# A change to a kernel

A Trainium2 kernel in raw Bass. Each change is traced through the code before it is run; then its result is given, and at the end why.

## The inputs

From the reference program:

~~~python
kernel_name = 'mk_hybrid_d1_jaxref_r8_bd9ab5'
~~~

The reference program's inputs, by name, type and shape:

~~~text
L0_attn_a_x: float32 [4, 1024, 256]
L0_attn_a_lora_start_indices: int32 [4]
L0_attn_a_Wq: float32 [256, 256]
L0_attn_a_Aq: float32 [4, 16, 256]
L0_attn_a_Bq: float32 [4, 256, 16]
L0_attn_a_Wk: float32 [256, 256]
L0_attn_a_Ak: float32 [4, 16, 256]
L0_attn_a_Bk: float32 [4, 256, 16]
L0_attn_a_Wv: float32 [256, 256]
L0_attn_a_Av: float32 [4, 16, 256]
L0_attn_a_Bv: float32 [4, 256, 16]
L0_attn_a_Wo: float32 [256, 256]
L0_attn_a_Ao: float32 [4, 16, 256]
L0_attn_a_Bo: float32 [4, 256, 16]
L0_attn_b_w_in: float32 [256, 1288]
L0_attn_b_conv_w: float32 [768, 4]
L0_attn_b_conv_b: float32 [768]
L0_attn_b_dt_bias: float32 [8]
L0_attn_b_A_log: float32 [8]
L0_attn_b_D: float32 [8]
L0_attn_b_norm_w: float32 [512]
L0_attn_b_w_out: float32 [512, 256]
L0_ffn_Wr: float32 [256, 4]
L0_ffn_br: float32 [4]
L0_ffn_Wg: float32 [4, 256, 1024]
L0_ffn_Wu: float32 [4, 256, 1024]
L0_ffn_Wd: float32 [4, 1024, 256]
~~~

## The kernel

This version passes the check below. Parts that the changes do not touch are left out, as marked.

~~~python
from contextlib import ExitStack
import numpy as np
import concourse.bass as bass
from concourse import mybir
F32 = mybir.dt.float32
F32R = mybir.dt.float32r
BF16 = mybir.dt.bfloat16
I32 = mybir.dt.int32
U32 = mybir.dt.uint32
ALU = mybir.AluOpType
ACT = mybir.ActivationFunctionType
AX = mybir.AxisListType.X
P = 128
BATCH, SEQ, D = 4, 1024, 256
DT = D // P
T = SEQ // P
NT = BATCH * T
HEADS, DH = 16, 16
GROUP = 4
GROUPS = HEADS // GROUP
ADAPTERS, RANK = 4, 16
EXPERTS, FF = 4, 1024
SLOTS = NT + EXPERTS - 1
# ... lines 24 to 28 left out
class Semaphores:
    def __init__(self, nc, ctx):
        self.nc, self.ctx, self.held = nc, ctx, {}
    def __call__(self, name):
        if name not in self.held:
            self.held[name] = self.ctx.enter_context(self.nc.semaphore(name))
# ... lines 35 to 59 left out
def attention(nc, X, C, A):
    HALF = T // 2
    UNITS = BATCH * GROUPS
    BUFS = 5
    RING = 7
    BANKS = 4
# ... lines 66 to 71 left out
    NC = len(CHUNKS)
    TOTAL = 2 * UNITS * NC
# ... lines 74 to 81 left out
    def issued_after(N):
        return CUTS[N + 1]
# ... lines 84 to 87 left out
    def cut(at):
        whole = int(at)
        return min(TOTAL, 2 * NC * whole + sum(x <= at - whole for x in chunk_at) // 2 * 2)
    CUTS = [cut(1 + LEAD)] + [cut(1 + U + LEAD + core_at[n]) for U in range(UNITS) for n in range(CORE)]
    def max_piece_after(p):
        N = next(N for N in range(-1, UNITS * CORE) if issued_after(N) >= (p + 1) * NC)
        return N + 2
    MAX_AT = {}
    for p in range(2, 2 * UNITS):
        MAX_AT.setdefault(max_piece_after(p), []).append(p)
    LORA_AT, XT_AT, OUT_AT, QK_AT, V_AT, LORA_O_AT = (1, 4, 9), (6, 7, 12, 13), (15, 17, 19, 21), (2, 8, 14, 20), (2, 8, 14, 20), 11
    def pieces_after(U, n):
        b, s = U // GROUPS, U % GROUPS
        found = [("max", p) for p in MAX_AT.get(U * CORE + n, [])]
        if s == 0 and b + 1 < BATCH and n in LORA_AT:
            found.append(("lora", b + 1, LORA_AT.index(n)))
        if s == 0 and b + 1 < BATCH and n in XT_AT:
            found.append(("xt", b + 1, XT_AT.index(n)))
        if s == 0 and b >= 1 and n in OUT_AT:
            found.append(("out", b - 1, OUT_AT.index(n)))
        if s % 2 == 1 and b + 1 < BATCH and n in QK_AT:
            found.append(("qk", 2 * b + 2 + s // 2, QK_AT.index(n)))
        if s == 2 and b + 1 < BATCH and n in V_AT:
            found.append(("v", b + 1, V_AT.index(n)))
# ... lines 112 to 114 left out
    EARLY = ([("lora", 0, m) for m in range(2)] + [("xt", 0, i) for i in range(4)] + [("qk", 0, i) for i in range(4)] +
             [("lora", 0, m) for m in (2, 3)] + [("v", 0, i) for i in range(4)])
    AMID = {9: ("qk", 1, 0), 17: ("qk", 1, 1), 25: ("qk", 1, 2), 29: ("max", 0), 33: ("qk", 1, 3), 55: ("max", 1)}
    LATE = [("out", BATCH - 1, i) for i in range(4)]
    entries = list(EARLY)
    for k in range(CUTS[0]):
        entries.append(("chunk", k))
        if k in AMID:
            entries.append(AMID[k])
    for U in range(UNITS):
        for n in range(CORE):
            N = U * CORE + n
            entries += [("chunk", k) for k in range(issued_after(N - 1), issued_after(N))]
            entries += pieces_after(U, n)
    entries += LATE
    BANK = {e: i % BANKS for i, e in enumerate(entries)}
    BY_DVE = [e for e in entries if e[0] in ("lora", "out")]
    BY_ACT = [e for e in entries if e[0] in ("xt", "qk", "v", "max")]
    PIECES = [e for e in entries if e[0] != "chunk"]
# ... lines 134 to 139 left out
    BEFORE = {e: entries[i - BANKS] for i, e in enumerate(entries) if i >= BANKS}
    assert len(BANK) == len(entries)
    with ExitStack() as held, ExitStack() as ctx:
        sems = Semaphores(nc, held)
        def sb(name, shape, dt=F32):
            return ctx.enter_context(nc.sbuf_tensor("a_" + name, shape, dt))
        def sem(name):
            return sems("a_" + name)
        ps_e = ctx.enter_context(nc.psum_tensor("a_ps_e", [P, HEAD_BANKS, 512], F32))
        ps_m = ctx.enter_context(nc.psum_tensor("a_ps_m", [P, BANKS, 512], F32))
        ps_a = ctx.enter_context(nc.psum_tensor("a_ps_a", [P, 512], F32))
# ... lines 151 to 161 left out
        a_cat = sb("a_cat", [64, 4, D])
        low_and_less = sb("low_and_less", [P, 4, D])
        a_sel = low_and_less[0:64]
        w_t = sb("w_t", [P, 4, DT, D])
        b_t = sb("b_t", [64, 4, D])
        w_eff = sb("w_eff", [P, DT, 4, D])
# ... lines 168 to 174 left out
        xn = sb("xn", [P, HALF, D])
# ... lines 176 to 178 left out
        high = sb("high", [P, 2, 512])
        low = sb("low", [P, 2, 512])
        q_st = sb("q_st", [P, BUFS, SEQ], F32R)
        k_st = sb("k_st", [P, BUFS, SEQ], F32R)
        vals = sb("vals", [P, 2, T, (HEADS + 1) * 17])
        peak = sb("peak", [P, 2, 2, T, 2])
        less = sb("less", [P, 2, 2 * T])
        less_t = low_and_less[64:64 + 2 * T, 0].rearrange("p (a q) -> p a q", a=2)
        stats = C["stats"]
        scr = [nc.dram_tensor(f"a_scr_{n}", (2, HEADS // 2, 4, DH, SEQ), F32, kind="Internal").ap() for n in "qk"]
        sums_d = nc.dram_tensor("a_sums", (2, 2, 2, GROUP, 512), F32, kind="Internal").ap()
        inverse_d = nc.dram_tensor("a_inverse", (2, 2, 2 * GROUP, 512), F32, kind="Internal").ap()
# ... lines 191 to 201 left out
        pair_in = [C["sems"](f"rows_pair{i}") for i in range(BUFS)]
        rows_in = [C["sems"](f"rows_top{i}") for i in range(BUFS)]
        score_ps, chunk_max, less_ready = sem("score_ps"), sem("chunk_max"), sem("less_ready")
# ... lines 205 to 214 left out
        def parts(blk, i):
            if blk == 0 and i >= 2:
                return first_high[:, i % 2], first_low[:, i % 2]
            return high[:, i % 2], low[:, i % 2]
        def keep(eng, blk, i):
            eng.wait_ge(low_ready, 4 * blk + i + 1)
            n, half = i % 2, i // 2
            to = scr[n][blk % 2, :, :, :, half * 512:(half + 1) * 512]
            hi, lo = parts(blk, i)
            for c, part in enumerate(((hi, hi, None, lo), (hi, lo, None, hi))[n]):
                if part is not None:
                    eng.dma_start(to[:, c], part).then_inc(scr_out[i % 2], 16)
        block = ctx.enter_context(nc.Block())
        @block.sync
        def _(sp):
            x = A["x"]
            for m, name in enumerate("qkvo"):
                sp.dma_start(w_nat[:, m], A["W" + name].rearrange("(t p) d -> p t d", p=P)).then_inc(w_in, 16)
# ... lines 233 to 235 left out
            for m, name in enumerate("qkvo"):
                for t in range(2):
                    sp.dma_start(b_nat[:, m, t], A["B" + name][:, t * P:(t + 1) * P, :].rearrange("e p r -> p e r")
                                 ).then_inc(b_in, 16)
            sp.wait_ge(scr_ready, 2)
            for n in range(2):
                for par in range(2):
                    for half in range(2):
                        sp.dma_start(scr[n][par, :, 2, :, half * 512:(half + 1) * 512],
                                     high[:, n]).then_inc(scr_filled, 16)
# ... lines 246 to 251 left out
            def put_rows(p):
                sp.wait_ge(piece_act, ACT_NO["max", p] + 1)
                for r in range(2):
                    sp.dma_start(q_st[64 * r + 32:64 * r + 33, p % BUFS, :].bitcast(F32), less_t[r * T:(r + 1) * T, p % 2, :]).then_inc(rows_in[p % BUFS], 16)
            def collect(U, c):
                sp.wait_ge(acc_sb, 2 * U + c + 1)
                b, g = U // GROUPS, U % GROUPS
# ... lines 259 to 270 left out
                sp.dma_start(sums[:, c], sums_d[B % 2, c].rearrange("a u (k q) -> (a u k) q", q=32)
                             ).then_inc(sums_in[c], 16)
            def store_inverse(B, c):
                sp.wait_ge(inverted, 2 * B + c + 1)
                sp.dma_start(inverse_d[B % 2, c].rearrange("u (k q) -> (u k) q", q=32), sums[:, c]
                             ).then_inc(inverse_out[c], 16)
            def spread_inverse(B, c):
                sp.wait_ge(inverse_out[c], 16 * (B + 1))
                if B >= 1:
                    sp.wait_ge(normed, 2 * B - 1 + c)
                sp.dma_start(den[:, c], inverse_d[B % 2, c].unsqueeze(1).to_broadcast([2 * GROUP, DH, 512])
                             ).then_inc(den_in[c], 16)
            for i in range(4):
                swap(0, i)
            for i in (0, 2):
                keep(sp, 0, i)
            sp.wait_ge(pair_in[0], 32)
            for b in range(1, BATCH):
                sp.dma_start(X[:, b * T:(b + 1) * T], x[:, b * T:(b + 1) * T]).then_inc(x_in[b], 16)
            for i in range(3):
                swap(1, i)
            keep(sp, 1, 0)
            put_rows(0)
            swap(1, 3)
            for i in (1, 2):
                keep(sp, 1, i)
            put_rows(1)
            keep(sp, 1, 3)
            for U in range(UNITS):
                b, g = U // GROUPS, U % GROUPS
                more = b + 1 < BATCH
                for n in range(CORE):
                    for p in MAX_AT.get(U * CORE + n, []):
                        put_rows(p)
                    if U >= 1 and n == 2:
                        collect(U - 1, 1)
                    if U >= 2 and U % 2 == 0 and n == 4:
                        gather_sums(U - 1, 1)
                    if U >= 2 and U % 2 == 0 and n == 8:
                        store_inverse(U // 2 - 1, 1)
                    if U >= 2 and U % 2 == 0 and n == 10:
                        spread_inverse(U // 2 - 1, 1)
                    if g % 2 == 1 and more and n in (3, 9, 15, 21):
# ... lines 314 to 321 stand in the diff
                        gather_sums(U, 0)
                    if n == 18 and U % 2 == 1:
                        store_inverse(U // 2, 0)
                    if n == 20 and U % 2 == 1:
                        spread_inverse(U // 2, 0)
            collect(UNITS - 1, 1)
            gather_sums(UNITS - 1, 1)
            store_inverse(UNITS // 2 - 1, 1)
            spread_inverse(UNITS // 2 - 1, 1)
            sp.wait_ge(normed, UNITS)
        @block.vector
        def _(dve):
            step = Steps(dve, dve_step)
            step(nc.vector.memset(causal[:, 0:512 - P], 0.0))
            step(nc.vector.tensor_copy(causal[:, 512 - P:], C["neg"][:, 0]))
            dve.wait_ge(tables_in, 16 * 5)
            step(nc.vector.tensor_copy(starts[:], starts_i[:]))
            step(nc.vector.memset(picked[:], 0.0))
            for b in range(BATCH):
                step(nc.vector.tensor_scalar(picked[:, 0, 0:ADAPTERS], starts[:], float(b), None, ALU.is_le))
                step(nc.vector.tensor_reduce(picked[:, 1, 0:1], picked[:, 0, 0:ADAPTERS], AX, ALU.add))
                step(nc.vector.tensor_scalar(picked[:, 2, 0:1], picked[:, 1, 0:1], -1.0, 0.0, ALU.add, ALU.max))
                step(nc.vector.tensor_scalar(picked[:, 3, b:b + 1], picked[:, 2, 0:1], C["adapter"][0:64, :], None,
                                             ALU.is_equal))
            dve.sem_inc(picked_ready, 1)
            def row_moments(b, t):
                if t == 0:
                    dve.wait_ge(x_in[b], 32 if b == 0 else 16)
                step(nc.vector.bn_stats(stats[:, b * T + t], X[:, b * T + t]), wait=False)
            def moments(b):
                dve.wait_ge(dve_step, step.n)
                for t in range(b * T, (b + 1) * T):
                    step(nc.vector.bn_aggr(mean_var[:, t], stats[:, t]), wait=t + 1 == (b + 1) * T)
                nc.vector.tensor_scalar(var_eps[:, b * T:(b + 1) * T], mean_var[:, b * T:(b + 1) * T, 1], LN_EPS, None,
                                        ALU.add).then_inc(var_ready, 1)
            def norm(b, t):
                if t == 0:
                    dve.wait_ge(rstd_ready, b + 1)
                if t == 0 and b >= 1:
                    dve.wait_ge(piece_ps, PIECE_NO["xt", b - 1, 3] + 1)
                if t == HALF:
                    dve.wait_ge(piece_ps, PIECE_NO["xt", b, 1] + 1)
                nc.vector.tensor_scalar(xn[:, t % HALF], X[:, b * T + t], mean_var[:, b * T + t, 0:1],
                                        rstd[:, b * T + t:b * T + t + 1], ALU.subtract, ALU.mult).then_inc(xn_ready, 1)
            def merge(b, m):
# ... lines 367 to 370 left out
                nc.vector.tensor_tensor(w_eff[:, :, m, :], w_t[:, m], ps_m[:, BANK[e]].rearrange("p (t o) -> p t o", t=DT),
                                        ALU.add).then_inc(piece_dve, 1)
            def add_out(b, i):
# ... lines 374 to 376 left out
                nc.vector.tensor_tensor(to, to, ps_m[:, BANK[e]].rearrange("p (t d) -> p t d", t=2), ALU.add
                                        ).then_inc(piece_dve, 1)
            def maxima(k0, k1):
                for k in range(k0, k1):
                    p, (i, c, r) = k // NC, CHUNKS[k % NC]
                    bank, w = BANK["chunk", k], width(k)
                    dve.wait_ge(score_ps, k + 1)
                    if c == i // HALF:
                        nc.vector.tensor_tensor_reduce(ps_m[:, bank, 0:w], ps_m[:, bank, 0:w], causal[:, 512 - w:], 1.0,
                                                       MASKED, ALU.add, ALU.max, peak[:, p % 2, r, i, c:c + 1]
                                                       ).then_inc(chunk_max, 1)
                    else:
                        nc.vector.tensor_reduce(peak[:, p % 2, r, i, c:c + 1], ps_m[:, bank, 0:w], AX, ALU.max
                                                ).then_inc(chunk_max, 1)
                    if k % NC == NC - 1:
                        fold(p)
            def fold(p):
                at = peak[:, p % 2]
                dve.wait_ge(chunk_max, (p + 1) * NC)
# ... lines 396 to 398 left out
                nc.vector.tensor_scalar(less[:, p % 2].rearrange("p (r t) -> p r t", r=2), at[:, :, :, 0], -1.0, None,
# ... lines 400 to 433 left out
            for U in range(UNITS):
                b, g = U // GROUPS, U % GROUPS
                more = b + 1 < BATCH
                for n in range(CORE):
                    N = U * CORE + n
                    maxima(issued_after(N - 1), issued_after(N))
                    if g == 0 and more and n in LORA_AT:
                        merge(b + 1, LORA_AT.index(n))
                    if g == 2 and b >= 1 and n == LORA_O_AT:
                        merge(b, 3)
                    if g == 0 and b >= 1 and n in OUT_AT:
                        add_out(b - 1, OUT_AT.index(n))
                    if g == 0 and more and n in (2, 3, 8, 10):
                        t = 2 * (2, 3, 8, 10).index(n)
# ... lines 448 to 457 left out
            invert(UNITS // 2 - 1, 1)
# ... lines 459 to 462 left out
        def _(pool):
            nc.gpsimd.memset(high[:, 0], 0.0).then_inc(scr_ready, 1)
            nc.gpsimd.memset(high[:, 1], 1.0).then_inc(scr_ready, 1)
# ... lines 466 to 469 left out
            def select(b, m):
                if b >= 1:
                    pool.wait_ge(piece_ps, PIECE_NO["lora", b - 1, m] + 1)
                nc.gpsimd.tensor_tensor(a_sel[:, m], a_cat[:, m], picked[:, 3, b:b + 1].to_broadcast([64, D]), ALU.mult
# ... lines 474 to 488 left out
                hi, lo = parts(blk, i)
                nc.gpsimd.tensor_tensor(lo, raw[:, i], hi, ALU.subtract).then_inc(low_ready, 1)
            def load(p):
                blk = p // 4
                for k in range(2):
                    pool.wait_ge(scr_out[k], 96 * (blk + 1))
                if p == 0:
                    pool.wait_ge(scr_filled, 16 * 8)
                if p >= BUFS:
                    pool.wait_ge(shifted_ps, ((p - BUFS) // 2 + 1) * 2 * CORE)
                for n, to in enumerate((q_st, k_st)):
                    pool.dma_start(to[:, p % BUFS, :],
                                   scr[n][blk % 2, 2 * (p % 4):2 * (p % 4) + 2].rearrange("h c d q -> (h c d) q")
                                   ).then_inc(pair_in[p % BUFS], 16)
            def mask(U, n):
                M = U * CORE + n
                pool.wait_ge(exp_done, 2 * M + 2)
                q0 = begin(n // 2)
                tile = probs[:, M % RING, :, q0:q0 + P]
                nc.gpsimd.affine_select(tile, tile, [[0, 2], [1, P]], ALU.is_ge, 0.0, base=0, channel_multiplier=-1
                                        ).then_inc(masked, 1)
            def scale(B, c):
                pool.wait_ge(den_in[c], 16 * (B + 1))
                pool.wait_ge(out_in[c], 64 * (2 * B + 2))
                k = B % 2
                nc.gpsimd.tensor_tensor(out_t[:, k, c * 512:(c + 1) * 512], out_t[:, k, c * 512:(c + 1) * 512], den[:, c],
                                        ALU.mult).then_inc(normed, 1)
            inverse_std(0)
            pool.wait_ge(picked_ready, 1)
            for m in range(4):
                select(0, m)
            for i in range(4):
                remainder(0, i)
            for p in range(4):
                load(p)
            pool.wait_ge(rope_in, 16)
            for m in range(3):
                select(1, m)
            for i in range(4):
                for part in range(3):
                    rotate(1, i, part)
                if i >= 1:
                    remainder(1, i - 1)
# ... lines 532 to 539 stand in the diff
                for n in range(CORE):
                    if DIAG[n // 2]:
                        mask(U, n)
                    if g % 2 == 1 and more and n in ROPE_AT:
                        i, part = ROPE_AT[n]
                        if part < 3:
                            rotate(2 * b + 2 + g // 2, i, part)
                        else:
                            remainder(2 * b + 2 + g // 2, i)
                    if g % 2 == 0 and U >= 2 and (U - 1) // GROUPS + 1 < BATCH and n in ROPE_THEN:
                        blk, (i, part) = (U - 1) // GROUPS * 2 + 2 + (U - 1) % GROUPS // 2, ROPE_THEN[n]
                        if part < 3:
                            rotate(blk, i, part)
                        else:
                            remainder(blk, i)
                    if n == 0 and U >= 1 and U + 1 < UNITS:
                        load(2 * (U + 1) + 1)
                    if n == 14 and U + 2 < UNITS:
                        load(2 * (U + 2))
                    if g == 1 and b + 2 < BATCH and n == 22:
                        inverse_std(b + 2)
                    if g == 3 and b + 2 < BATCH and n in (10, 11, 12):
                        select(b + 2, n - 10)
                    if g == 2 and b >= 1 and n == 8:
                        select(b, 3)
                    if U % 2 == 1 and n == 23:
                        scale(U // 2, 0)
                    if U >= 2 and U % 2 == 0 and n == 13:
                        scale(U // 2 - 1, 1)
            scale(UNITS // 2 - 1, 1)
        @block.scalar
        def _(act):
            def evacuate(e):
                act.wait_ge(piece_ps, PIECE_NO[e] + 1)
                what, k, i = e[0], e[1], e[-1]
                bank = ps_m[:, BANK[e]]
                if what == "xt":
                    if k >= 1 and i == 0:
                        act.wait_ge(piece_ps, max(PIECE_NO["qk", 2 * k - 1, 3], PIECE_NO["v", k - 1, 3]) + 1)
                    nc.scalar.copy(x_t[:, i % 2, i // 2 * 512:i // 2 * 512 + 512], bank).then_inc(piece_act, 1)
                elif what == "qk":
                    if k >= 1:
                        act.wait_ge(low_ready, 4 * (k - 1) + i + 1)
                    nc.scalar.copy(raw[:, i], bank).then_inc(piece_act, 1)
                elif what == "v":
                    if k >= 2 and i == 0:
                        act.wait_ge(pv_done, (k - 1) * GROUPS * NS)
# ... lines 587 to 590 left out
                else:
                    if k >= 2:
                        act.wait_ge(rows_in[(k - 2) % BUFS], 32 * ((k - 2) // BUFS + 1))
# ... lines 594 to 607 left out
            def exponential(U, n):
                N = U * CORE + n
                if N >= RING:
                    act.wait_ge(pv_done, (N - RING) // 2 + 1)
                q0 = begin(n // 2)
                for r in range(2):
                    act.wait_ge(shifted_ps, 2 * N + r + 1)
                    nc.scalar.activation(probs[:, N % RING, r, q0:], ps_e[:, (2 * N + r) % HEAD_BANKS, q0:], ACT.Exp,
                                         scale=DH ** -0.5).then_inc(exp_done, 1)
            act.dma_start(starts_i[:], A["starts"].rearrange("(a n) -> a n", a=1).to_broadcast([64, ADAPTERS])
                          ).then_inc(tables_in, 16)
            for m, name in enumerate("qkvo"):
                act.dma_start(a_cat[:, m], A["A" + name].rearrange("e r d -> (e r) d")).then_inc(tables_in, 16)
            for m in range(4):
                act.wait_ge(wt_ps, m + 1)
                nc.scalar.copy(w_t[:, m], ps_e[:, m % HEAD_BANKS, :].rearrange("p (t d) -> p t d", t=DT)).then_inc(wt_sb, 1)
            act.dma_start(rope[:], A["rope"]).then_inc(rope_in, 16)
            for m in range(4):
                act.wait_ge(wt_ps, 5 + m)
                nc.scalar.copy(b_t[:, m], ps_e[0:64, (4 + m) % HEAD_BANKS, 0:D]).then_inc(wt_sb, 1)
            for e in EARLY:
                if e == ("v", 0, 0):
                    for i in range(4):
                        round_high(0, i)
                    for i in (1, 3):
                        keep(act, 0, i)
                if e in ACT_NO:
                    evacuate(e)
            for k in range(CUTS[0]):
                if k in AMID:
                    evacuate(AMID[k])
                if k in (25, 33, 41, 49):
                    round_high(1, (25, 33, 41, 49).index(k))
            for U in range(UNITS):
                b, g = U // GROUPS, U % GROUPS
                more = b + 1 < BATCH
                for n in range(CORE):
                    exponential(U, n)
                    for e in pieces_after(U, n):
                        if e in ACT_NO:
                            evacuate(e)
                    if U >= 1 and n == 2:
                        take_sums(U - 1, 1)
                    if n == 10:
# ... lines 652 to 658 stand in the diff
        def _(pe):
            ident = C["ident"]
            pe.wait_ge(w_in, 16 * 4)
            for m in range(4):
                if m >= HEAD_BANKS:
                    pe.wait_ge(wt_sb, m - HEAD_BANKS + 1)
                for d in range(DT):
                    for o in range(2):
                        last = nc.tensor.transpose(ps_e[:, m % HEAD_BANKS, d * D + o * P:d * D + o * P + P],
                                                   w_nat[:, m, o, d * P:(d + 1) * P], ident)
                last.then_inc(wt_ps, 1)
            pe.wait_ge(b_in, 16 * 8)
            for m in range(4):
                pe.wait_ge(wt_sb, 4 + m - HEAD_BANKS + 1)
                for o in range(2):
                    last = nc.tensor.transpose(ps_e[0:64, (4 + m) % HEAD_BANKS, o * P:(o + 1) * P],
                                               b_nat[:, m, o].rearrange("p e r -> p (e r)"), ident)
                last.then_inc(wt_ps, 1)
            def bank_of(e):
                if e in BEFORE:
                    old = BEFORE[e]
                    if old[0] == "chunk":
                        pe.wait_ge(chunk_max, old[1] + 1)
                    elif old in ACT_NO:
                        pe.wait_ge(piece_act, ACT_NO[old] + 1)
                    else:
                        pe.wait_ge(piece_dve, DVE_NO[old] + 1)
                return ps_m[:, BANK[e]]
            def low_rank(b, m):
                bank = bank_of(("lora", b, m))
                pe.wait_ge(selected, SELECT_NO[b, m] + 1)
                if b == 0:
                    pe.wait_ge(wt_sb, 5 + m)
                for d in range(DT):
                    last = nc.tensor.matmul(bank[:, d * D:(d + 1) * D], a_sel[:, m, d * P:(d + 1) * P], b_t[:, m],
                                            start=(d == 0), stop=(d == DT - 1), skip_group_check=True)
                last.then_inc(piece_ps, 1)
            def turn_x(b, i):
                bank = bank_of(("xt", b, i))
                d, half = i % 2, i // 2
                pe.wait_ge(xn_ready, b * T + half * HALF + HALF)
                for t in range(HALF):
                    last = nc.tensor.transpose(bank[:, t * P:(t + 1) * P], xn[:, t, d * P:(d + 1) * P], ident)
                last.then_inc(piece_ps, 1)
# ... lines 703 to 711 left out
            def values(b, i):
# ... lines 713 to 715 left out
                for t in range(2):
                    for d in range(DT):
                        last = nc.tensor.matmul(bank[:, t * D:(t + 1) * D], x_t[:, d, (2 * i + t) * P:(2 * i + t + 1) * P],
                                                w_eff[:, d, 2], start=(d == 0), stop=(d == DT - 1))
                last.then_inc(piece_ps, 1)
            def project_out(b, i):
# ... lines 722 to 724 left out
                for t in range(2):
                    for d in range(DT):
                        last = nc.tensor.matmul(bank[:, t * D:(t + 1) * D],
# ... lines 728 to 730 left out
            def turn_less(p):
                bank = bank_of(("max", p))
                pe.wait_ge(less_ready, p + 1)
                nc.tensor.transpose(bank[0:2 * T, 0:P], less[:, p % 2], ident).then_inc(piece_ps, 1)
# ... lines 735 to 739 left out
                elif e[0] == "qk":
                    project(e[1], e[2])
                elif e[0] == "v":
                    values(e[1], e[2])
                elif e[0] == "out":
                    project_out(e[1], e[2])
                else:
                    turn_less(e[1])
            def scores(k):
                p, (i, c, _) = k // NC, CHUNKS[k % NC]
                banks = [bank_of(("chunk", k + r)) for r in range(2)]
                if k % NC == 0:
                    pe.wait_ge(pair_in[p % BUFS], 32 * (p // BUFS + 1))
                w = width(k)
                for r in range(2):
                    nc.tensor.matmul(banks[r][:, 0:w], q_st[rows(r), p % BUFS, i * P:(i + 1) * P],
                                     k_st[rows(r), p % BUFS, 512 * c:512 * c + w], start=True, stop=True
                                     ).then_inc(score_ps, 1)
            def shifted(U, n):
                N, p = U * CORE + n, 2 * U + n % 2
                c, j = STEPS[n // 2]
                q0 = begin(n // 2)
                if n < 2:
                    pe.wait_ge(rows_in[p % BUFS], 32 * (p // BUFS + 1))
                if N >= 1:
                    pe.wait_ge(exp_done, max(2 * N + 2 - HEAD_BANKS, 1))
                for r in range(2):
                    nc.tensor.matmul(ps_e[:, (2 * N + r) % HEAD_BANKS, q0:], k_st[rows(r), p % BUFS, j * P:(j + 1) * P],
                                     q_st[rows(r), p % BUFS, 512 * c + q0:512 * (c + 1)], start=True, stop=True
                                     ).then_inc(shifted_ps, 1)
            def weigh(U, m):
                c, j = STEPS[m]
                b, g = U // GROUPS, U % GROUPS
                pe.wait_ge(exp_done, 2 * (U * CORE + 2 * m + 2))
                pe.wait_ge(masked, 2 * (U * sum(DIAG) + sum(DIAG[:m + 1])))
                if m == 0 and g == 0:
                    pe.wait_ge(piece_act, ACT_NO["v", b, 3] + 1)
                if j == 0 and (U, m) != (0, 0):
                    pe.wait_ge(acc_sb, 2 * U + c)
                q0 = begin(m)
                for u in range(GROUP):
                    h = g * GROUP + u
                    last = nc.tensor.matmul(ps_a[32 * u:32 * u + 32, q0:], vals[:, b % 2, j, 17 * h:17 * h + 32],
# ... lines 783 to 788 stand in the diff
                scores(k)
                if k + 1 in AMID:
                    piece(AMID[k + 1])
            for U in range(UNITS):
                for n in range(CORE):
                    N = U * CORE + n
                    shifted(U, n)
                    for k in range(issued_after(N - 1), issued_after(N), 2):
                        scores(k)
                    for e in pieces_after(U, n):
# ... lines 799 to 804 stand in the diff
                piece(e)
        ctx.close()
        sems.clear("a_")
def routed_ffn(nc, X, C, F, name):
    FT = FF // P
    HALVES = 2
    PER = NT // HALVES
    XE = 4
    MARKS = 3
    with ExitStack() as held, ExitStack() as ctx:
        sems = Semaphores(nc, held)
        def sb(n, shape, dt=F32):
            return ctx.enter_context(nc.sbuf_tensor(name + n, shape, dt))
        def sem(n):
            return sems(name + n)
        ps_g = ctx.enter_context(nc.psum_tensor(name + "ps_g", [P, 2, 512], F32))
        ps_u = ctx.enter_context(nc.psum_tensor(name + "ps_u", [P, 2, 512], F32))
        ps_h = ctx.enter_context(nc.psum_tensor(name + "ps_h", [P, 2, 512], F32))
        ps_x = ctx.enter_context(nc.psum_tensor(name + "ps_x", [P, 512], F32))
        ps_y = ctx.enter_context(nc.psum_tensor(name + "ps_y", [P, 512], F32))
        w_gu = sb("w_gu", [P, EXPERTS, DT, 2, FF])
        w_hi = sb("w_hi", [P, EXPERTS, DT, 2 * FF], F32R)
        w_d = sb("w_d", [P, EXPERTS, FT, D])
        w_r = sb("w_r", [P, DT, 32])
        lanes = sb("lanes", [P, 1 + P])
        b_r = sb("b_r", [P, EXPERTS])
        mean_var = sb("mean_var", [P, NT, 2])
        var_eps = sb("var_eps", [P, NT])
        rstd = sb("rstd", [P, NT])
        logits = sb("logits", [P, NT, EXPERTS])
        w_sums = sb("w_sums", [P, EXPERTS])
        shift = sb("shift", [P, NT, EXPERTS])
        best = sb("best", [P, NT])
        expd = sb("expd", [P, NT, EXPERTS])
        top_w = sb("top_w", [P, NT])
        hot = sb("hot", [P, NT, EXPERTS])
        taken = sb("taken", [P, NT])
        hot_b = sb("hot_b", [P, NT, EXPERTS], BF16)
        before_b = sb("before_b", [P, P], BF16)
        ones_b = sb("ones_b", [P, P], BF16)
        ones = sb("ones", [P, NT])
        upto = sb("upto", [P, NT, EXPERTS])
        place = sb("place", [P, NT, EXPERTS])
        over = sb("over", [P, EXPERTS, NT])
        tiles = sb("tiles", [P, EXPERTS])
        first = sb("first", [P, EXPERTS])
# ... lines 851 to 872 left out
        hid_t = flat[:, 0:FF]
        rows = flat[:, FF:FF + 2 * D].rearrange("p (a d) -> p a d", a=2)
        xe = flat[:, free:free + XE * D].rearrange("p (a d) -> p a d", a=XE)
        xe_n = flat[:, free + XE * D:free + (XE + 2) * D].rearrange("p (a d) -> p a d", a=2)
        gate, hid = (flat[:, free + (XE + 2) * D + FF * k:free + (XE + 2) * D + FF * (k + 1)] for k in range(2))
        xe_hi = sb("xe_hi", [P, D], F32R)
        xe_lo = sb("xe_lo", [P, D], F32R)
        warm = sb("warm", [P, 1])
        loaded, saved, cleared, wd_in = (sem(n) for n in ("loaded", "saved", "cleared", "wd_in"))
        w_in = [sem(f"w_in{e}") for e in range(EXPERTS)]
# ... lines 883 to 901 left out
        PIECES = [(e, d) for e in range(EXPERTS) for d in range(DT)]
# ... lines 903 to 905 left out
        block = ctx.enter_context(nc.Block())
        @block.sync
        def _(sp):
            sp.wait_ge(cleared, 1)
            sp.dma_start(w_r[:, :, 0:EXPERTS], F["Wr"].rearrange("(t p) e -> p t e", p=P)).then_inc(loaded, 16)
            sp.dma_start(b_r[:], F["br"].rearrange("(a e) -> a e", a=1).to_broadcast([P, EXPERTS])).then_inc(loaded, 16)
            sp.dma_start(lanes[:], F["lanes"]).then_inc(loaded, 16)
            for e in range(EXPERTS):
# ... lines 914 to 919 left out
            for e in range(EXPERTS):
                sp.dma_start(w_d[:, e], F["Wd"][e].rearrange("(t p) d -> p t d", p=P)).then_inc(wd_in, 16)
# ... lines 922 to 928 left out
        def _(dve):
# ... lines 930 to 934 left out
            step(nc.vector.tensor_copy(before_b[:], C["before"]))
# ... lines 936 to 949 left out
            def all_experts(v):
                return v.unsqueeze(2).to_broadcast([P, NT, EXPERTS])
            dve.wait_ge(sums_ps, 1)
            nc.vector.tensor_copy(w_sums[:], ps_y[:, 0:EXPERTS]).then_inc(sums_taken, 1)
# ... lines 954 to 956 left out
            per_tile = [P, NT, EXPERTS]
# ... lines 958 to 961 left out
            def scores(h):
                some = slice(h * PER, (h + 1) * PER)
                dve.wait_ge(turned_ps, h + 1)
                step(nc.vector.tensor_tensor(
                    logits[:, some].rearrange("p (u k) e -> p u k e", k=4),
                    (ps_x, ps_y)[h][:].rearrange("p (k u c) -> p u k c", k=4, u=4)[:, :, :, 0:EXPERTS],
                    rstd[:, some].rearrange("p (u k) -> p u k", k=4).unsqueeze(3).to_broadcast([P, 4, 4, EXPERTS]),
# ... lines 969 to 981 left out
            for e in range(1, EXPERTS):
# ... lines 983 to 986 left out
            totals = ps_g[:, 1, 0:P].rearrange("p (t e) -> p t e", e=EXPERTS)
            for e in range(EXPERTS):
                step(nc.vector.tensor_tensor_scan(upto[:, :, e], ones[:], totals[:, :, e], 0.0, ALU.mult, ALU.add),
                     wait=e + 1 == EXPERTS)
            step(nc.vector.tensor_tensor(place[:], upto[:], totals, ALU.subtract))
            step(nc.vector.tensor_tensor(place[:], place[:], ps_g[:, 0, 0:P].rearrange("p (t e) -> p t e", e=EXPERTS),
                                         ALU.add))
            step(nc.vector.tensor_tensor(over[:], upto[:, NT - 1, :].unsqueeze(2).to_broadcast([P, EXPERTS, NT]),
                                         C["tile_tokens"].unsqueeze(1).to_broadcast([P, EXPERTS, NT]), ALU.is_gt))
            step(nc.vector.tensor_reduce(tiles[:], over[:], AX, ALU.add))
            step(nc.vector.memset(first[:], 0.0))
            for e in range(1, EXPERTS):
                step(nc.vector.tensor_tensor(first[:, e:e + 1], first[:, e - 1:e], tiles[:, e - 1:e], ALU.add))
            step(nc.vector.tensor_scalar(over[:, :, 0], first[:], float(P), None, ALU.mult))
            step(nc.vector.tensor_tensor(place[:], place[:], over[:, :, 0].unsqueeze(1).to_broadcast([P, NT, EXPERTS]),
# ... lines 1002 to 1022 left out
            for e in range(2, EXPERTS):
# ... lines 1024 to 1063 left out
            def take(j):
                dve.wait_ge(xe_ps, j + 1)
                nc.vector.tensor_copy(xe_hi[:], ps_x[:, 0:D]).then_inc(xe_sb, 1)
                dve.wait_ge(xe_sb, j + 1)
                nc.vector.tensor_tensor(xe_lo[:], ps_x[:, 0:D], xe_hi[:].bitcast(F32), ALU.subtract
                                        ).then_inc(xe_split, 1)
            def combine(j):
                dve.wait_ge(up_ps, j + 1)
                dve.wait_ge(gate_sb, j + 1)
                nc.vector.tensor_tensor(hid, gate, ps_u[:].rearrange("p b f -> p (b f)"), ALU.mult
# ... lines 1074 to 1077 left out
            def result(j):
# ... lines 1079 to 1081 left out
                nc.vector.scalar_tensor_tensor(rows[:, j % 2], ps_y[:, 0:D], scale[:, j:j + 1], xe[:, j % XE], ALU.mult,
# ... lines 1083 to 1195 left out
        def _(pe):
# ... lines 1197 to 1260 left out
            def up(j, e):
# ... lines 1262 to 1265 left out
                for k, ps, done in ((0, ps_g, gate_ps), (1, ps_u, up_ps)):
                    for c in range(FF // 512):
                        col = k * FF + c * 512
                        high = w_hi[:, bass.ds(e, 1), :, col:col + 512]
                        low = w_gu[:, bass.ds(e, 1), :, k, c * 512:(c + 1) * 512].bitcast(F32R)
                        terms = [(xe_hi, high), (xe_hi, low), (xe_lo, high)]
# ... lines 1272 to 1279 left out
            def down(j, e):
                pe.wait_ge(ht_lo, j + 1)
                pe.wait_ge(ht_hi, j + 1)
                if j == 0:
                    pe.wait_ge(wd_in, 16 * EXPERTS)
# ... lines 1285 to 1287 left out
                for f in range(FT):
                    last = nc.tensor.matmul(ps_y[:, 0:D], hid_t[:, f * P:(f + 1) * P],
# ... lines 1290 to 1292 left out
            def turn_hidden(j):
                pe.wait_ge(hid_ready, j + 1)
                for f in range(FT):
                    last = nc.tensor.transpose(ps_h[:, f // 4, (f % 4) * P:(f % 4 + 1) * P], hid[:, f * P:(f + 1) * P],
                                               ident)
                last.then_inc(ht_ps, 1)
            def expert_of(j):
                return pe.value_load(owner_i[0:1, j:j + 1], min_val=0, max_val=EXPERTS - 1)
# ... lines 1301 to 1314 left out
def mamba(nc, X, C, M):
# ... lines 1316 to 1321 left out
    with ExitStack() as ctx:
        def sb(n, shape, dt=F32):
            return ctx.enter_context(nc.sbuf_tensor("m_" + n, shape, dt))
        def sem(n):
            return C["sems"]("m_" + n)
        def ps(n, banks=1):
            return ctx.enter_context(nc.psum_tensor("m_ps_" + n, [P, banks, 512], F32))
        ps_r, ps_t, ps_b, ps_y, ps_o, ps_s, ps_z = ps("r", 2), ps("t"), ps("b"), ps("y"), ps("o"), ps("s"), ps("z")
        w_in = sb("w_in", [P, DT, IN_PROJ])
        w_out = sb("w_out", [P, ZT, D])
# ... lines 1332 to 1342 left out
        xn = sb("xn", [P, T, D])
# ... lines 1344 to 1370 left out
        acs_d = nc.dram_tensor("m_acs_rows", (2, T, MHEADS, P), F32, kind="Internal").ap()
# ... lines 1372 to 1387 left out
        block = ctx.enter_context(nc.Block())
# ... lines 1389 to 1392 left out
        def _(sp):
            sp.dma_start(w_in[:], M["w_in"].rearrange("(t p) e -> p t e", p=P)).then_inc(loaded, 16)
            sp.dma_start(w_out[:], M["w_out"].rearrange("(t p) d -> p t d", p=P)).then_inc(loaded, 16)
            with nc.allow_non_contiguous_dma(reason="a few hundred words of parameters"):
# ... lines 1397 to 1399 left out
                for k in range(2):
                    sp.dma_start(skip[k * HDIM:(k + 1) * HDIM, :],
                                 M["D"].rearrange("(a t two) -> two a t", a=1, two=2)[k].to_broadcast([HDIM, ZT])
# ... lines 1403 to 1428 left out
        def _(dve):
# ... lines 1430 to 1527 left out
            def last(N):
# ... lines 1529 to 1531 left out
                nc.vector.scalar_tensor_tensor(X[:, N], ps_z[:, 0, 0:D], rms[:], X[:, N], ALU.mult, ALU.add
# ... lines 1533 to 1566 left out
        def _(pool):
            pool.wait_ge(stats_ready, 1)
            inverse_root(nc, rstd[:], var_eps[:], C).then_inc(rstd_ready, 1)
            def keep(b, t):
                N = b * T + t
                pool.wait_ge(xn_ready, N + 1)
                nc.gpsimd.tensor_tensor(X[:, N], X[:, N], xn[:, t], ALU.add).then_inc(xn_added, 1)
# ... lines 1574 to 1593 left out
            for t in range(T):
                keep(0, t)
            for b in range(BATCH):
# ... lines 1597 to 1603 left out
                for t in range(T):
# ... lines 1605 to 1609 left out
                    if b + 1 < BATCH:
                        keep(b + 1, t)
            root(NT - 1)
        @block.scalar
        def _(act):
# ... lines 1615 to 1681 left out
            for b in range(BATCH):
# ... lines 1683 to 1702 left out
                for t in range(T):
# ... lines 1704 to 1709 left out
                    if b + 1 < BATCH and t in XT_AT:
                        turned_x(b + 1, XT_AT.index(t))
# ... lines 1712 to 1716 left out
        def _(pe):
# ... lines 1718 to 1816 left out
            def output(N):
# ... lines 1818 to 1820 left out
                for k in range(ZT):
                    one = nc.tensor.matmul(ps_z[:, 0, 0:D], y_t[:, k * P:(k + 1) * P], w_out[:, k], start=(k == 0),
# ... lines 1823 to 1828 left out
            for b in range(BATCH):
# ... lines 1830 to 1842 left out
                tokens(b, 0)
                gram(b, 0)
                off(b, 0)
                for t in range(T):
                    N = b * T + t
                    if t + 1 < T:
                        add_state(b, t)
                    skips(b, t)
                    diagonal(b, t)
                    if t + 1 < T:
                        tokens(b, t + 1)
                    if t >= 1:
                        turn_y(N - 1)
                    if t + 1 < T:
                        off(b, t + 1)
                        gram(b, t + 1)
                    if t >= 1:
                        output(N - 1)
                    if b + 1 < BATCH and t in XT_AT:
                        turn_x(b + 1, XT_AT.index(t))
                    if b + 1 < BATCH and t == DT_AT:
                        sizes(b + 1)
            turn_y(NT - 1)
            output(NT - 1)
def constants():
    i = np.arange(P)
    inv = (10000.0 ** (-np.arange(0, DH, 2) / DH)).astype(np.float32)
    ang = (np.arange(SEQ, dtype=np.float32)[:, None] * inv[None, :]).astype(np.float32)
    cos, sin = np.cos(ang), np.sin(ang)
    rope = np.stack([np.repeat(cos, 2, 1), np.stack([-sin, sin], -1).reshape(SEQ, DH)], 0).astype(np.float32)
    rope = np.ascontiguousarray(np.tile(rope.transpose(2, 0, 1), (P // DH, 1, 1)))
    neg = np.stack([np.where(i[None, :] > i[:, None], MASKED, 0.0), np.where(i[None, :] < i[:, None], MASKED, 0.0)], 1)
    table = np.zeros((P, CONSTS), np.float32)
    table[:, 0:P] = np.eye(P)
    table[:, P:3 * P] = neg.reshape(P, 2 * P)
    table[:, 3 * P:4 * P] = (i[:, None] < i[None, :])
    table[:, 4 * P:5 * P] = (i[:, None] <= i[None, :])
    table[:, 5 * P] = i // RANK
    table[:, 5 * P + 1:5 * P + 1 + SLOTS] = np.arange(SLOTS)
    table[:, 5 * P + 1 + SLOTS:5 * P + 1 + SLOTS + NT] = P * np.arange(NT)
    table[:, CONSTS - 1] = -0.5
    lanes = np.concatenate([i[:, None], np.tile(i[None, :], (P, 1))], 1).astype(np.float32)
    return {"const_table": table, "const_rope": rope, "const_lanes": lanes}
# ... lines 1886 to 1894 stand in the diff
            "upto": table[:, 4 * P:5 * P],
            "minus_half": table[:, CONSTS - 1:CONSTS],
            "adapter": table[:, 5 * P:5 * P + 1],
            "slot_no": table[:, 5 * P + 1:5 * P + 1 + SLOTS],
            "tile_tokens": table[:, 5 * P + 1 + SLOTS:CONSTS - 1],
# ... lines 1900 to 1905 stand in the diff
            def _(sp):
                sp.dma_start(table[:], I["const_table"]).then_inc(begun, 16)
                sp.wait_ge(begun, 16)
        for phase in phases:
            phase(nc, X, C, I, out)
# ... lines 1911 to 1916 stand in the diff
    def phase(nc, X, C, I, out):
        F = {k: I["L0_ffn_" + k] for k in ("Wr", "br", "Wg", "Wu", "Wd")}
        F["lanes"] = I["const_lanes"]
        F["x_rows"] = nc.dram_tensor(which + "x_rows", (NT * P, D), F32, kind="Internal").ap()
        F["turn"] = ("g1_", "g2_").index(which)
        F["y_rows"] = (nc.dram_tensor(which + "y_rows", (NT * P, D), F32, kind="Internal").ap() if F["turn"] == 0
                       else out.rearrange("b s d -> (b s) d"))
        routed_ffn(nc, X, C, F, which)
    return phase
def phase_mamba(nc, X, C, I, out):
    mamba(nc, X, C, {k: I["L0_attn_b_" + k]
                     for k in ("w_in", "conv_w", "conv_b", "dt_bias", "A_log", "D", "norm_w", "w_out")})
PHASES = [phase_attention, phase_ffn("g1_"), phase_mamba, phase_ffn("g2_")]
def kernel(**inputs):
    import concourse.bacc as bacc
    from concourse.bass_utils import run_bass_kernel_spmd
    nc = bacc.Bacc("TRN2", target_bir_lowering=False, num_devices=1)
    arrays = {k: np.ascontiguousarray(v) for k, v in {**inputs, **constants()}.items()}
    I = {k: nc.dram_tensor(k, a.shape, mybir.dt.from_np(a.dtype), kind="ExternalInput").ap()
         for k, a in arrays.items()}
    out = nc.dram_tensor("out", (BATCH, SEQ, D), F32, kind="ExternalOutput").ap()
    program(nc, I, out, PHASES)
    return run_bass_kernel_spmd(nc, [arrays], core_ids=[0]).results[0]["out"]
~~~

## The check

Each version is built for the chip and then run in the instruction-level simulator with its race detector on. The run must end, and the outputs must be finite and agree with the reference within bounds. A version can fail by a data race, a semaphore race, a deadlock, NaN or inf, wrong values, a read of memory that it has not written, or a refusal by the build. The simulator fills memory that was never written with NaN and refuses most reads of bytes that still belong to an earlier tile. The race detector takes semaphore waits and drains, with what follows from them, as order. Queue order serves between TensorE's matmuls and transposes, except in the row-tile case below; on another engine it does not order a compute instruction's write after an earlier compute instruction's read, whatever the distance. It also counts as data races, when nothing orders them, two engines on one PSUM bank and 32-partition quadrant, reads included; two matmuls from different row tiles of one tiling mode into one bank and quadrant; and two Pool instructions in which different Q7 cores both read or both write the same 16 partitions, the cores being counted from each operand's start partition. A wait on an engine's compute instruction covers its earlier compute instructions. Most reads of SBUF or PSUM bytes last written under another tensor's name are refused, padding included.

## Change 1, to the kernel above

~~~diff
--- before.py
+++ after.py
@@ -314,8 +314,8 @@
                         swap(2 * b + 2 + g // 2, (3, 9, 15, 21).index(n))
                     if g % 2 == 1 and more and n in (14, 20):
                         keep(sp, 2 * b + 2 + g // 2, (14, 20).index(n))
-                    if g % 2 == 0 and U >= 2 and (U - 1) // GROUPS + 1 < BATCH and n in (3, 9):
-                        keep(sp, (U - 1) // GROUPS * 2 + 2 + (U - 1) % GROUPS // 2, 2 + (3, 9).index(n))
+                    if g % 2 == 0 and U >= 2 and (U - 1) // GROUPS + 1 < BATCH and n in (5, 11):
+                        keep(sp, (U - 1) // GROUPS * 2 + 2 + (U - 1) % GROUPS // 2, 2 + (5, 11).index(n))
                     if n == (22 if g == 0 else 11):
                         collect(U, 0)
                     if n == 13 and U % 2 == 1:
@@ -532,8 +532,8 @@
             inverse_std(1)
             remainder(1, 3)
             ROPE_AT = {5: (0, 0), 6: (0, 1), 7: (0, 2), 11: (1, 0), 12: (0, 3), 13: (1, 1), 14: (1, 2), 17: (2, 0),
-                       18: (1, 3), 19: (2, 1), 20: (2, 2), 23: (3, 0)}
-            ROPE_THEN = {0: (3, 1), 1: (2, 3), 2: (3, 2), 7: (3, 3)}
+                       18: (1, 3), 19: (2, 1), 20: (2, 2)}
+            ROPE_THEN = {1: (3, 0), 2: (3, 1), 3: (2, 3), 4: (3, 2), 9: (3, 3)}
             for U in range(UNITS):
                 b, g = U // GROUPS, U % GROUPS
                 more = b + 1 < BATCH
@@ -652,7 +652,7 @@
                         take_sums(U, 0)
                     if g % 2 == 1 and more and n in (10, 16, 23):
                         round_high(2 * b + 2 + g // 2, (10, 16, 23).index(n))
-                    if g % 2 == 0 and U >= 2 and (U - 1) // GROUPS + 1 < BATCH and n == 5:
+                    if g % 2 == 0 and U >= 2 and (U - 1) // GROUPS + 1 < BATCH and n == 7:
                         round_high((U - 1) // GROUPS * 2 + 2 + (U - 1) % GROUPS // 2, 3)
             take_sums(UNITS - 1, 1)
         @block.tensor
@@ -783,6 +783,12 @@
                                             probs[:, (U * CORE + 2 * m + u // 2) % RING, u % 2, q0:], start=(j == 0),
                                             stop=(j == HALF * (c + 1) - 1), tile_position=(0, 32 * u))
                 last.then_inc(pv_done, 1)
+            last_bank = BANK["chunk", TOTAL - 1]
+            assert all(BANK[e] != last_bank for e in entries[entries.index(("chunk", TOTAL - 1)) + 1:-len(LATE)])
+            def keep_warm():
+                pe.wait_ge(chunk_max, TOTAL)
+                nc.tensor.matmul(ps_m[:, last_bank], q_st[:, (2 * UNITS - 1) % BUFS, 0:P],
+                                 k_st[:, (2 * UNITS - 1) % BUFS, 0:512], start=True, stop=True)
             for e in EARLY:
                 piece(e)
             for k in range(0, CUTS[0], 2):
@@ -799,6 +805,8 @@
                         piece(e)
                     if n % 2 == 0 and N >= 4:
                         weigh((N - 4) // CORE, (N - 4) % CORE // 2)
+                    if issued_after(N - 2) == TOTAL:
+                        keep_warm()
             for m in (NS - 2, NS - 1):
                 weigh(UNITS - 1, m)
             for e in LATE:
@@ -1886,9 +1894,12 @@
 CONSTS = 5 * P + 1 + SLOTS + NT + 1
 def program(nc, I, out, phases):
     with ExitStack() as ctx:
+        with ExitStack() as under:
+            hid = [under.enter_context(nc.sbuf_tensor("hidden_" + k, [P, FF], F32R)) for k in ("high", "less")]
         X = ctx.enter_context(nc.sbuf_tensor("x_res", [P, NT, D], F32))
         table = ctx.enter_context(nc.sbuf_tensor("table", [P, CONSTS], F32))
         C = {
+            "hid": hid,
             "ident": table[:, 0:P],
             "neg": table[:, P:3 * P].rearrange("p (a k) -> p a k", a=2),
             "before": table[:, 3 * P:4 * P],
@@ -1900,6 +1911,7 @@
         }
         C["stats"] = ctx.enter_context(nc.sbuf_tensor("row_statistics", [P, NT, 6], F32))
         C["sems"] = Semaphores(nc, ctx)
+        C["wd_rows"] = nc.dram_tensor("down_rows", (EXPERTS * P, 2 * FF // P * D), F32, kind="Internal").ap()
         C["begun"] = begun = ctx.enter_context(nc.semaphore("begun"))
         with nc.Block() as block:
             @block.sync
@@ -1911,6 +1923,7 @@
 def phase_attention(nc, X, C, I, out):
     A = {k: I["L0_attn_a_" + k] for k in ("Wq", "Wk", "Wv", "Wo", "Aq", "Ak", "Av", "Ao", "Bq", "Bk", "Bv", "Bo")}
     A["x"] = I["L0_attn_a_x"].rearrange("b (t p) d -> p (b t) d", p=P)
+    A["Wd"] = I["L0_ffn_Wd"]
     A["starts"], A["rope"] = I["L0_attn_a_lora_start_indices"], I["const_rope"]
     attention(nc, X, C, A)
 def phase_ffn(which):
~~~

### Trace

1. The hunks in the diff's order.
 - Sync: `keep` for parts 2 and 3 moves from n in (3, 9) to (5, 11). It touches `low_ready`, `scr_out` and the DRAM scratch `scr`.
 - Pool: rotate (3, 0) moves from n=23 to n=1 of the next unit. The later entries become 2:(3,1), 3:(2,3), 4:(3,2), 9:(3,3).
 - Scalar: `round_high(..., 3)` moves from n=5 to n=7.
 - PE: a new `keep_warm` with a bank assertion. It reads `q_st` and `k_st` slot 31 % 5 = 1 and writes `ps_m[:, last_bank]`.
 - PE loop: `keep_warm()` runs at the end of a step when `issued_after(N - 2) == TOTAL`.
 - program: two F32R tensors `hidden_*` are allocated and released before X. `C["hid"]`, `C["wd_rows"]` and `A["Wd"]` are added.

2. Rope order, first trip: U=1 (g=1, b=0), block 2. Pool does (2,2) at n=20. In U=2, with `(U-1)//GROUPS*2+2+(U-1)%GROUPS//2` = 2, it does (3,0) at n=1, (3,1) at 2, remainder 2 at 3, (3,2) at 4 and remainder 3 at 9. All three rotations of i=3 precede ACT's `round_high(2, 3)` at n=7, and remainder 3 follows it. ACT issued `round_high(2, 2)` at n=23 of U=1, ahead of remainder 2. The sequence per block is unchanged: parts 0, 1, 2, then the remainder.

3. Can the later steps make a cycle? Sync's `keep(2, 2)` at U=2, n=5 waits `low_ready >= 4*2+3 = 11`, from Pool n=3. `keep(2, 3)` at n=11 waits 12, from Pool n=9. Pool then reaches n=14 and `load(2*(U+2))` = load(8), blk 2, waiting `scr_out[k] >= 96*3`. Each producer comes earlier in step order, and PE needs Sync's rows only at n < 2. Evacuating `qk` block 3, part 3, at U=3, n=20, needs `low_ready >= 4*2+3+1 = 12`, met at U=2. The middle trip, U=6, moves by the same offsets. The last is U=12: (11)//4+1 = 3 < 4. U=14 gives (13)//4+1 = 4, so it is skipped. No cycle appears in the printed lines; the bodies of `rotate`, `round_high` and `swap` are left out.

4. `keep_warm` operands: both are F32R in SBUF, K=128, stationary 128 columns, moving 512 columns, and the output is fp32 in one 2 KiB bank. That fits the one-bank limit stated by the Trainium skill's "PSUM — Partial Sum Buffer". `load(31)` writes all 128 rows of each slot ("h c d" = 2*4*16), so nothing read is unwritten, given that scores of p=31 waited `pair_in`.

5. Bank: is anything else using `last_bank`? `pe.wait_ge(chunk_max, TOTAL)` means DVE finished its last chunk read. The assertion says entries between the last chunk and LATE use other banks. `load(31)` is issued at U=14, n=0, so PE can finish its last scores no earlier than U=14 without stalling on the load. The entries that may follow are ("lora", 3, 3) (its `pieces_after` line is left out), ("max", 30) and ("max", 31), at most three, on the three other banks modulo 4. "out" for batch 2 sits at U=12. The assertion plausibly holds. LATE writes on PE follow all warm matmuls in queue order, and their DVE reads wait `piece_dve`'s producer side through `piece_ps`.

6. SBUF side: who else writes slot 1 of `q_st`? `put_rows(31)` does: `q_st[64 * r + 32:64 * r + 33, p % BUFS, :]`, that is partitions 32 and 96, slot 1, all 1024 columns. The new matmul reads `q_st[:, (2 * UNITS - 1) % BUFS, 0:P]`, which includes those partitions, columns 0 to 127. The question is whether anything orders the two.

7. Timing by step. Let N* be the first N with `issued_after(N) >= 32*NC = TOTAL`. `max_piece_after(31)` returns N*+2, so ("max", 31) is a piece of step N*+2. `keep_warm` first satisfies `issued_after(N - 2) == TOTAL` at N = N*+2 too. In that step PE runs `shifted`, then `turn_less(31)`, which increments `piece_ps`, then possibly `weigh`, then `keep_warm`.

8. The DMA's chain: `turn_less(31)` gives `piece_ps`, ACT's evacuation gives `piece_act`, and Sync waits `piece_act >= ACT_NO["max", 31] + 1` before writing. That orders the DMA after PE instructions up to `turn_less(31)`. `keep_warm` comes later on PE, so its read is outside what the chain covers.

9. The other direction: does `keep_warm` wait for the DMA? Its only wait is `chunk_max >= TOTAL`, a DVE count reached before `fold(31)` even produces `less`. The wait on `rows_in[1]` for p=31 is in `shifted(15, 1)`: `if n < 2`, value 32*(31//5+1) = 224. Could that already have passed? `shifted(15, 1)` needs `put_rows(31)`, hence `turn_less(31)` earlier on PE, so N*+2 is at most step (15, 0) in a program that ends. The first `keep_warm` is in that step and precedes `shifted(15, 1)`. The intervening `weigh` waits `exp_done`, `masked`, `acc_sb` and, at a batch start, `piece_act`. These cover steps four back; none carries completion of the row DMA.

10. Thus the DMA write of rows 32 and 96 and the first warm matmul's read of them are unordered both ways. Any warm matmuls between there and `shifted(15, 1)` have the same gap; those after it are ordered by `rows_in[1]`. `k_st` slot 1 gets no row write from `put_rows`, so that operand is clean.

11. Allocation: `hid` is 2*4096 bytes, released by `under` before `x_res` (32*256*4 = 32 KiB) is allocated, so net space does not grow. No printed line reads `C["hid"]`, `wd_rows` or `A["Wd"]`, so no stale name is read.

12. Weighing: the moved rope steps keep their waits, and the warm product is overwritten or ignored, so values would survive. The one fault is the unordered pair on `q_st` partitions 32 and 96 of slot 1. It follows from program structure on every schedule, whatever LEAD is. A data race on SBUF between the Sync-issued DMA and TensorE is forecast to be reported first.

Verdict before the run: it fails with a data race (chance of passing: 5 in 100).

### Result

The version deadlocked.

~~~text
DeadlockException: Deadlock detected!
simulate(): machine quiescent with 33 timeline(s) still parked — deadlock:
  core 0 I-1023: parked on SemWait { wait: SyncWait { sync_type: semaphore, id: 143, ant_name: Some("a_score_ps"), wait_mode: sem_ge_imm, wait_value: Some(61), wait_reg: None }, receive_overhead_ns: 7 }
  core 0 I-157: parked on SemWait { wait: SyncWait { sync_type: semaphore, id: 122, ant_name: Some("a_piece_act"), wait_mode: sem_ge_imm, wait_value: Some(20), wait_reg: None }, receive_overhead_ns: 0 }
  core 0 I-2827: parked on SemWait { wait: SyncWait { sync_type: semaphore, id: 147, ant_name: Some("a_exp_done"), wait_mode: sem_ge_imm, wait_value: Some(4), wait_reg: None }, receive_overhead_ns: 35 }
[cut]
~~~

## Trying a fix

In the printed part of the cut message, one timeline waits for `a_score_ps` 61, which is `maxima` at chunk 60. The waits for `a_exp_done` 4 and `a_piece_act` 20 are likely Pool's `mask(0, 1)` and Sync's `put_rows`. The added test `issued_after(N - 2) == TOTAL` starves them. At N = 0 it reads `CUTS[-1]`, the last entry, which equals TOTAL = 2 * UNITS * NC. So PE calls `keep_warm` at the end of step 0 and waits for `chunk_max` to reach TOTAL, while it has yet to issue the later scores itself. Every other printed call passes at least -1, so guarding this test suffices. The race of trace steps 6 to 10 is still there. Reading `k_st` as stationary operand avoids the rows `put_rows` writes and needs no later wait.

~~~diff
--- before.py
+++ after.py
@@ -788,5 +788,5 @@
             def keep_warm():
                 pe.wait_ge(chunk_max, TOTAL)
-                nc.tensor.matmul(ps_m[:, last_bank], q_st[:, (2 * UNITS - 1) % BUFS, 0:P],
+                nc.tensor.matmul(ps_m[:, last_bank], k_st[:, (2 * UNITS - 1) % BUFS, 0:P],
                                  k_st[:, (2 * UNITS - 1) % BUFS, 0:512], start=True, stop=True)
             for e in EARLY:
@@ -806,5 +806,5 @@
                     if n % 2 == 0 and N >= 4:
                         weigh((N - 4) // CORE, (N - 4) % CORE // 2)
-                    if issued_after(N - 2) == TOTAL:
+                    if N >= 2 and issued_after(N - 2) == TOTAL:
                         keep_warm()
             for m in (NS - 2, NS - 1):
~~~

The guard removes the only early `keep_warm`, so PE goes on to step 1, and the real warm matmuls begin only after every chunk has been issued. Slot 1 of `k_st` is written last by `load(31)`, which the scores of p = 31 awaited through `pair_in`, so both operands are ordered. The result is never read. The remaining risk is a wait in the left-out `rotate` or `round_high` that disagrees with the moved steps; their order is unchanged, so this weighs little. Chance of passing: 88 in 100.

The patched version passed the check.

The pass confirms that the guard cures the deadlock; the patched version was not run on a chip. It does not prove the `k_st` hunk, since no run showed the race or tested that hunk alone. That hunk adds no wait and keeps the warm matmuls. A wait in `keep_warm` for `rows_in[1]` to reach 224 would order the `q_st` read too, but would hold PE for the row DMA. Assigning two waits to Pool and Sync rests partly on left-out lines.

## Why change 1 failed

The deciding rule is Python's: a negative index counts from the end of a list. The last cut must equal `TOTAL`, because `cut` caps it there and the added `BANK["chunk", TOTAL - 1]` needs the last chunk to be issued. Before the change the smallest argument in a printed call was -1, which reads the first cut. The unsatisfiable wait is in the program itself, so a chip would hang too; the Trainium skill's "Debugging Trainium Hangs" names unsatisfiable semaphore waits as a usual cause.

The trace in hindsight. Step 7 went wrong: "`keep_warm` first satisfies `issued_after(N - 2) == TOTAL` at N = N*+2 too." It assumed a monotone sequence and never evaluated N=0, though `return CUTS[N + 1]` and the loop's first N were printed. Step 3 looked for a cycle only in the rope moves, and its "No cycle appears in the printed lines" is false of the whole diff: PE waits at step 0 for chunks that it issues only later. Step 5, which relied on the new wait, never tested whether it could be met at its first emission. Step 9 repeats step 7's error in "The first `keep_warm` is in that step". Step 12's "The one fault is the unordered pair" is false, and its claim of a fault "on every schedule" fails for the failing version, where no warm matmul ever issues.

The second fault, from steps 6 to 10, is sound on paper for the warm matmuls from step N*+2 up to `shifted(15, 1)`, but no run showed it. The patched version does not have it, because its warm matmuls read only `k_st`.

To carry over. When a new condition looks up a Python list at an offset before the loop's current index, evaluate it at the first trips: a negative index wraps to the last element and can emit an end-of-kernel wait at the start.
